# A change to a kernel

A Trainium2 kernel in Tile for eight cores. Each change is traced through the code before it is run; then its result is given, and at the end why.

## The inputs

From the reference program:

~~~python
kernel_name = 'mk_macaron_d1_jaxref_r8_86ccf9'
~~~

The reference program's inputs, by name, type and shape, before any split over the cores:

~~~text
L0_attn_hidden_states: bfloat16 [8, 256, 256]
L0_attn_Wq: bfloat16 [256, 256]
L0_attn_Wk: bfloat16 [256, 64]
L0_attn_Wv: bfloat16 [256, 64]
L0_attn_Wo: bfloat16 [256, 256]
L0_ffn_W_fc: bfloat16 [1024, 256]
L0_ffn_W_proj: bfloat16 [256, 1024]
~~~

## The kernel

This version passes the check below. Lines that stand in the diff are not repeated here, as marked.

~~~python
import numpy as np
from contextlib import ExitStack
import ml_dtypes
from concourse import bass, mybir
from concourse.masks import make_identity
BF = mybir.dt.bfloat16
F32 = mybir.dt.float32
ALU = mybir.AluOpType
ACTF = mybir.ActivationFunctionType
AX = mybir.AxisListType.X
ALL8 = ("core_a", "core_b", "hbm")
GROUPS = [list(range(8))]
EPS32 = float(np.finfo(np.float32).eps)
def input_shard_spec():
    return {
        "L0_attn_hidden_states": (ALL8, None, None),
        "L0_ffn_W_fc": (ALL8, None),
        "L0_ffn_W_proj": (None, ALL8),
    }
def rope_tables():
    freq = 1.0 / 10000.0 ** (np.arange(0, 8, 2, dtype=np.float32) / 8)
    ang = np.arange(256, dtype=np.float32)[None, :] * freq[:, None]
    cos, sin = np.cos(ang), np.sin(ang)
    tab = np.zeros((4, 32, 3, 256), np.float32)
    for e in range(8):
        c, s = cos[e // 2], sin[e // 2] * (1 if e % 2 else -1)
        tab[:, e, 0], tab[:, 16 + e, 0] = c, c
        tab[:, e, 1], tab[:, 16 + e, 1] = s, s
        tab[:, e, 2], tab[:, 16 + e, 2] = c, s
    tab[:, 8:16, 0] = 1.0
    tab[:, 8:16, 2] = 1.0
    return tab.reshape(128, 768).astype(ml_dtypes.bfloat16)
def kernel(tc, ins, outs):
    nc = tc.nc
    V, S, P, T = nc.vector, nc.scalar, nc.gpsimd, nc.tensor
    E = mybir.EngineType
    x_d, out = ins["L0_attn_hidden_states"], outs[0]
    table = nc.inline_tensor(rope_tables(), name="rope")
    with ExitStack() as es:
        one = es.enter_context(tc.sbuf_pool(name="one", bufs=1))
        mmp = es.enter_context(tc.psum_pool(name="mmp", bufs=4))
        yp = es.enter_context(tc.psum_pool(name="yp", bufs=2))
        tpp = es.enter_context(tc.psum_pool(name="tpp", bufs=1))
        wmp = es.enter_context(tc.psum_pool(name="wmp", bufs=1))
        def sb(shape, dt, name):
            return one.tile(shape, dt, name=name)
        wfc = sb([128, 256], BF, "wfc")
        wpj = sb([128, 2, 128], BF, "wpj")
        x_in = sb([128, 2, 256], BF, "x_in")
        wq = sb([128, 2, 256], BF, "wq")
        wk = sb([128, 2, 64], BF, "wk")
        wv = sb([128, 2, 64], BF, "wv")
        wo = sb([128, 2, 256], BF, "wo")
        tab = sb([128, 3, 256], BF, "tab")
        cp = lambda ap: ap.rearrange("(c p) n -> p c n", p=128)
        nc.sync.dma_start(out=wfc[:], in_=ins["L0_ffn_W_fc"][:, :])
        nc.scalar.dma_start(out=wpj[:], in_=cp(ins["L0_ffn_W_proj"]))
        nc.sync.dma_start(out=x_in[:], in_=cp(x_d[0]))
        nc.sync.dma_start(out=wq[:], in_=cp(ins["L0_attn_Wq"]))
        nc.sync.dma_start(out=wk[:], in_=cp(ins["L0_attn_Wk"]))
        nc.sync.dma_start(out=wo[:], in_=cp(ins["L0_attn_Wo"]))
        nc.sync.dma_start(out=tab[:], in_=table[:, :].rearrange("p (k s) -> p k s", k=3))
# ... lines 63 to 83 stand in the diff
        P.memset(vaug[:], 1.0)
        ev1 = sb([128, 8, 2, 128], BF, "ev1")
# ... lines 86 to 189 stand in the diff
            def relu(self, half, eng):
                dst = self.r1[:, 4 * half:4 * half + 4, :]
                if eng is S:
# ... lines 193 to 403 stand in the diff
~~~

## The check

Each version is built for the chip and then run in the instruction-level simulator with its race detector on. The run must end, and the outputs must be finite and agree with the reference within bounds. A version can fail by a data race, a semaphore race, a deadlock, NaN or inf, wrong values, a read of memory that it has not written, or a refusal by the build. The simulator fills memory that was never written with NaN and refuses most reads of bytes that still belong to an earlier tile. Tile gives a tile its slot at its first write; tiles of one tag take their slots in the order in which the code first writes them, while other ready work may be reordered; a deadlock over slots is found when the kernel is built. The race detector takes semaphore waits and drains, with what follows from them, as order. Queue order serves between TensorE's matmuls and transposes, except in the row-tile case below; on another engine it does not order a compute instruction's write after an earlier compute instruction's read, whatever the distance. It also counts as data races, when nothing orders them, two engines on one PSUM bank and 32-partition quadrant, reads included; two matmuls from different row tiles of one tiling mode into one bank and quadrant; and two Pool instructions in which different Q7 cores both read or both write the same 16 partitions, the cores being counted from each operand's start partition. A wait on an engine's compute instruction covers its earlier compute instructions. Most reads of SBUF or PSUM bytes last written under another tensor's name are refused, padding included.

## Change 1, to the kernel above

~~~diff
--- before.py
+++ after.py
@@ -63,21 +63,32 @@
         nc.sync.dma_start(out=wv[:], in_=cp(ins["L0_attn_Wv"]))
         es.enter_context(tc.manual_schedule(engines={E.PE, E.DVE, E.Activation, E.Pool}))
         S.preload_act_table_set("natural_log_exp_and_others")
-        warm = sb([128, 512], BF, "warm")
-        V.memset(warm[:], 0.0)
+        zero = sb([128, 512], BF, "zero")
+        V.memset(zero[:], 0.0)
         cst = sb([128, 3], F32, "cst")
         V.memset(cst[:, 0:1], 4.0 * EPS32)
         V.memset(cst[:, 1:2], 1e-5)
         V.memset(cst[:, 2:3], -0.5)
-        eps4, eps5, mhalf = cst[:, 0:1], cst[:, 1:2], cst[:, 2:3]
+        eps5 = cst[:, 1:2]
         wps = wmp.tile([128, 512], F32, name="wps")
         def keep_warm(n):
             for _ in range(n):
-                T.matmul(wps[:], lhsT=warm[:, 0:128], rhs=warm[:], start=True, stop=True)
+                T.matmul(wps[:], lhsT=zero[:, 0:128], rhs=zero[:], start=True, stop=True)
         ident = sb([128, 128], BF, "ident")
         make_identity(nc, ident[:])
+        ones = sb([128, 128], BF, "ones")
+        mean1 = sb([128, 128], BF, "mean1")
+        nmean = sb([128, 128], BF, "nmean")
+        nsq = sb([128, 128], BF, "nsq")
+        cen = sb([128, 128], BF, "cen")
+        V.memset(ones[:], 1.0)
+        V.memset(mean1[:], 1.0 / 256)
+        V.memset(nmean[:], -1.0 / 256)
+        V.memset(nsq[:], -1.0 / 128)
+        V.tensor_scalar(cen[:], ident[:], -1.0 / 256, None, op0=ALU.add)
         wqx = sb([128, 2, 4, 4, 32], BF, "wqx")
         wkx = sb([128, 2, 2, 4, 32], BF, "wkx")
+        wvc = sb([128, 2, 64], BF, "wvc")
         vaug = sb([128, 2, 4, 17], BF, "vaug")
         P.memset(wqx[:], 0.0)
         P.memset(wkx[:], 0.0)
@@ -86,104 +97,130 @@
         ev2 = sb([128, 8, 256], BF, "ev2")
         w1l = sb([128, 2, 128], BF, "w1l")
         w2l = sb([128, 256], BF, "w2l")
-        def transpose2(dst, src, eng):
-            tp = tpp.tile([128, 2, 128], BF, name="tp", tag="tp")
-            for c in range(2):
-                T.transpose(tp[:, c, :], src(c), ident[:])
+        def mm(shape, dt=F32):
+            return mmp.tile(shape, dt, name="mm", tag="mm")
+        def transpose2(dst, src, eng, w=128):
+            tp = mm([128, 2, w], BF)
+            for c in range(2):
+                T.transpose(tp[:, c, :], src(c), ident[0:w, 0:w])
             (S.copy if eng is S else V.tensor_copy)(dst, tp[:])
         class Tern:
             def __init__(self, w3, name):
                 self.w3 = w3
-                self.ab, self.sg, self.m, self.q = (sb([128, 4, 64], BF, f"{n}_{name}") for n in ("ab", "sg", "m", "q"))
-                self.tot, self.thr = sb([128, 4], F32, f"tot_{name}"), sb([128, 4], F32, f"thr_{name}")
+                self.sg, self.sw, self.m, self.q = (sb([128, 4, 64], BF, f"{n}_{name}") for n in ("sg", "sw", "m", "q"))
+                self.ab = sb([128, 4, 64], F32, f"ab_{name}")
+                self.tot = sb([128, 4], F32, f"tot_{name}")
                 self.sc = sb([128, 4], BF, f"sc_{name}")
             def act(self):
                 S.activation(self.sg[:], self.w3, ACTF.Sign)
-                S.activation(self.ab[:], self.w3, ACTF.Abs)
+                S.activation(self.ab[:], self.w3, ACTF.Abs, scale=512.0 / 257)
             def total(self):
                 V.tensor_reduce(self.tot[:], self.w3, axis=AX, op=ALU.add, apply_absolute_value=True)
             def scale(self):
                 V.tensor_scalar(self.sc[:], self.tot[:], 1.0 / 64, 1e-8, op0=ALU.mult, op1=ALU.max)
-            def thresh(self):
-                V.tensor_scalar(self.thr[:], self.sc[:], 257.0 / 512, None, op0=ALU.mult)
-            def signed(self):
-                V.tensor_tensor(self.sg[:], self.sg[:], self.sc[:].unsqueeze(2).to_broadcast([128, 4, 64]), op=ALU.mult)
+                self.scb = self.sc[:].unsqueeze(2).to_broadcast([128, 4, 64])
+                P.tensor_tensor(self.sw[:], self.sg[:], self.scb, op=ALU.mult)
             def mask(self):
-                V.tensor_tensor(self.m[:], self.ab[:], self.thr[:].unsqueeze(2).to_broadcast([128, 4, 64]), op=ALU.is_gt)
+                V.tensor_tensor(self.m[:], self.ab[:], self.scb, op=ALU.is_gt)
             def final(self):
-                V.tensor_tensor(self.q[:], self.m[:], self.sg[:], op=ALU.mult)
+                V.tensor_tensor(self.q[:], self.m[:], self.sw[:], op=ALU.mult)
         fc = Tern(wfc[:].rearrange("p (g e) -> p g e", g=4), "fc")
         pj = Tern(wpj[:].rearrange("p c (g e) -> p (c g) e", g=2), "pj")
         fcq = fc.q[:].rearrange("p g e -> p (g e)")
         pjq = pj.q[:].rearrange("p (c g) e -> p c (g e)", c=2)
-        keep_warm(6)
+        xcT = sb([128, 2, 2, 128], BF, "xcT")
+        xc = sb([128, 2, 256], BF, "xc")
+        dg = sb([128, 2, 128], BF, "dg")
+        class Ln1:
+            def __init__(self, ck):
+                self.ck = ck
+                self.st, self.mv = sb([128, 6], F32, f"st_{ck}"), sb([128, 2], F32, f"mv_{ck}")
+            def stats(self):
+                V.bn_stats(self.st[:], x_in[:, self.ck, :])
+            def aggr(self):
+                V.bn_aggr(self.mv[:], self.st[:])
+            def center(self):
+                V.tensor_scalar(xc[:, self.ck, :], x_in[:, self.ck, :], self.mv[:, 0:1], None, op0=ALU.subtract)
+            def floor(self):
+                ve, c4 = sb([128, 1], F32, f"ve_{self.ck}"), sb([128, 1], F32, f"c4_{self.ck}")
+                P.tensor_scalar(ve[:], self.mv[:, 1:2], 1e-5, None, op0=ALU.add)
+                P.tensor_tensor(c4[:], ve[:], ve[:], op=ALU.mult)
+                P.tensor_scalar(dg[:, self.ck, :], ident[:], c4[:], 1024 * EPS32, op0=ALU.mult, op1=ALU.mult)
+            def transp(self, eng):
+                transpose2(xcT[:, self.ck, :, :], lambda c: xc[:, self.ck, c * 128:(c + 1) * 128], eng)
+        ln = [Ln1(0), Ln1(1)]
+        keep_warm(8)
         fc.act()
-        pj.act()
         fc.total()
         fc.scale()
-        fc.thresh()
-        fc.signed()
         fc.mask()
         fc.final()
         transpose2(w1l[:], lambda c: fcq[:, c * 128:(c + 1) * 128], S)
+        pj.act()
+        ln[0].stats()
+        ln[0].aggr()
+        ln[0].center()
+        ln[0].transp(S)
         pj.total()
         pj.scale()
-        def stats(xa, name):
-            st, mv = sb([128, 6], F32, f"st_{name}"), sb([128, 2], F32, f"mv_{name}")
-            V.bn_stats(st[:], xa)
-            V.bn_aggr(mv[:], st[:])
-            return mv
-        def rstd(mv, name):
-            ln, rs = sb([128, 1], F32, f"ln_{name}"), sb([128, 1], F32, f"rs_{name}")
-            S.activation(ln[:], mv[:, 1:2], ACTF.Ln, bias=eps5)
-            S.activation(rs[:], ln[:], ACTF.Exp, scale=-0.5)
-            return rs
-        def normed(dst, xa, mv, rs):
-            V.tensor_scalar(dst, xa, mv[:, 0:1], rs[:], op0=ALU.subtract, op1=ALU.mult)
         with tc.collective(replica_groups=GROUPS, shared_outs=[ev1[:], ev2[:]], sems=2) as cc:
             a, b = cc.sems
             n1 = cc.remote_dma_broadcast_einops(ev1[:], w1l[:], remote_sem=a, repeat="R p c f -> S p R c f")
-            keep_warm(2)
-            pj.thresh()
-            pj.signed()
+            ln[1].stats()
             pj.mask()
             pj.final()
+            keep_warm(4)
             transpose2(w2l[:].rearrange("p (c d) -> p c d", c=2), lambda c: pjq[:, c, :], S)
             n2 = cc.remote_dma_broadcast_einops(ev2[:], w2l[:], remote_sem=b, repeat="R p f -> S p R f")
             cc.wait_inc(a, n1, acquire=[ev1[:]])
             cc.wait_inc(b, n2, acquire=[ev2[:]])
-        xT0 = sb([128, 2, 2, 128], BF, "xT0")
-        for ck in range(2):
-            mv = stats(x_in[:, ck, :], f"a{ck}")
-            rs = rstd(mv, f"a{ck}")
-            xn0 = sb([128, 256], BF, f"xn0_{ck}")
-            normed(xn0[:], x_in[:, ck, :], mv, rs)
-            transpose2(xT0[:, ck, :, :], lambda c: xn0[:, c * 128:(c + 1) * 128], S)
-        keep_warm(4)
-        for c in range(2):
-            src = wq[:, c, :].rearrange("p (g j e) -> p j g e", g=4, j=4)
-            P.tensor_copy(wqx[:, c, :, :, 0:16], src)
-            for par in range(2):
-                P.tensor_copy(wqx[:, c, :, :, 16 + par:24:2], src[:, :, :, 1 - par:8:2])
-            srk = wk[:, c, :].rearrange("p (g e) -> p g e", g=4)
-            P.tensor_copy(wkx[:, 0, c, :, 0:16], srk)
-            P.tensor_copy(wkx[:, 0, c, :, 16:24], srk[:, :, 0:8])
-            for par in range(2):
-                P.tensor_copy(wkx[:, 1, c, :, par:8:2], srk[:, :, 1 - par:8:2])
-                P.tensor_copy(wkx[:, 1, c, :, 16 + par:24:2], srk[:, :, 1 - par:8:2])
+        ln[1].aggr()
+        ln[1].center()
+        ln[1].transp(S)
+        ln[0].floor()
+        ln[1].floor()
+        cmp_ = mm([128, 384])
+        for w_, o_, n_ in ((wq, 0, 256), (wk, 256, 64), (wv, 320, 64)):
+            for c in range(2):
+                T.matmul(cmp_[:, o_:o_ + n_], lhsT=mean1[:], rhs=w_[:, c, :], start=c == 0, stop=c == 1)
+        cm = sb([128, 384], BF, "cm")
+        S.copy(cm[:], cmp_[:])
+        keep_warm(2)
+        cmq = cm[:, 0:256].rearrange("p (g j e) -> p j g e", g=4, j=4)
+        cmk = cm[:, 256:320].rearrange("p (g e) -> p g e", g=4)
+        def less(dst, src, m):
+            P.tensor_tensor(dst, src, m, op=ALU.subtract)
+        def prep_k():
+            for c in range(2):
+                srk = wk[:, c, :].rearrange("p (g e) -> p g e", g=4)
+                less(wkx[:, 0, c, :, 0:16], srk, cmk)
+                less(wkx[:, 0, c, :, 16:24], srk[:, :, 0:8], cmk[:, :, 0:8])
+                for par in range(2):
+                    less(wkx[:, 1, c, :, par:8:2], srk[:, :, 1 - par:8:2], cmk[:, :, 1 - par:8:2])
+                    less(wkx[:, 1, c, :, 16 + par:24:2], srk[:, :, 1 - par:8:2], cmk[:, :, 1 - par:8:2])
+        def prep_q():
+            for c in range(2):
+                src = wq[:, c, :].rearrange("p (g j e) -> p j g e", g=4, j=4)
+                less(wqx[:, c, :, :, 0:16], src, cmq)
+                for par in range(2):
+                    less(wqx[:, c, :, :, 16 + par:24:2], src[:, :, :, 1 - par:8:2], cmq[:, :, :, 1 - par:8:2])
+                less(wvc[:, c, :], wv[:, c, :], cm[:, 320:384])
+        prep_k()
+        prep_q()
         woc = sb([128, 2, 256], BF, "woc")
         wos = sb([128, 2], F32, "wos")
-        V.tensor_reduce(wos[:], wo[:], axis=AX, op=ALU.add)
-        V.tensor_scalar(wos[:], wos[:], 1.0 / 256, None, op0=ALU.mult)
-        for c in range(2):
-            V.tensor_scalar(woc[:, c, :], wo[:, c, :], wos[:, c:c + 1], None, op0=ALU.subtract)
+        def prep_o():
+            V.tensor_reduce(wos[:], wo[:], axis=AX, op=ALU.add)
+            V.tensor_scalar(wos[:], wos[:], 1.0 / 256, None, op0=ALU.mult)
+            for c in range(2):
+                V.tensor_scalar(woc[:, c, :], wo[:, c, :], wos[:, c:c + 1], None, op0=ALU.subtract)
         class Ffn:
-            def __init__(self, xT, name):
-                self.xT, self.name = xT, name
-                self.r1, self.h = sb([128, 8, 128], BF, f"r1_{name}"), sb([128, 8, 128], BF, f"h_{name}")
+            def __init__(self, xT, w, name):
+                self.xT, self.w, self.name = xT, w, name
+                self.r1, self.h, self.hh = (sb([128, 8, w], BF, f"{n}_{name}") for n in ("r1", "h", "hh"))
                 self.z = [None, None]
             def up(self, half):
-                z = self.z[half] = mmp.tile([128, 4, 128], F32, name="mm", tag="mm")
+                z = self.z[half] = mm([128, 4, self.w])
                 for r in range(4):
                     for c in range(2):
                         T.matmul(z[:, r, :], lhsT=ev1[:, 4 * half + r, c, :], rhs=self.xT[:, c, :], start=c == 0, stop=c == 1)
@@ -193,211 +230,282 @@
                     S.activation(dst, self.z[half][:], ACTF.Relu)
                 else:
                     V.tensor_scalar(dst, self.z[half][:], 0.0, None, op0=ALU.max)
-            def square(self, half):
+            def square(self, half, eng=None):
                 sl = slice(4 * half, 4 * half + 4)
-                V.tensor_tensor(self.h[:, sl, :], self.r1[:, sl, :], self.r1[:, sl, :], op=ALU.mult)
+                (eng or V).tensor_tensor(self.h[:, sl, :], self.r1[:, sl, :], self.r1[:, sl, :], op=ALU.mult)
+            def square2(self, half, eng):
+                sl = slice(4 * half, 4 * half + 4)
+                eng.tensor_tensor(self.hh[:, sl, :], self.h[:, sl, :], self.h[:, sl, :], op=ALU.mult)
+            def down_t(self, half):
+                if half == 0:
+                    self.y = yp.tile([128, 2, self.w], F32, name="y", tag="y")
+                    T.matmul(self.y[:], lhsT=zero[:, 0:128], rhs=zero[:, 0:2 * self.w], start=True, stop=False)
+                for r in range(4 * half, 4 * half + 4):
+                    for d in range(2):
+                        T.matmul(self.y[:, d, :], lhsT=ev2[:, r, d * 128:(d + 1) * 128], rhs=self.h[:, r, :],
+                                 start=False, stop=r == 7 and d == 1)
+            def power_t(self, half, ck):
+                if half == 0:
+                    self.ms = tpp.tile([128, self.w], F32, name="tp", tag="tp")
+                    T.matmul(self.ms[:], lhsT=ones[:], rhs=dg[:, ck, :], start=True, stop=False)
+                for r in range(4 * half, 4 * half + 4):
+                    T.matmul(self.ms[:], lhsT=ones[:], rhs=self.hh[:, r, :], start=False, stop=r == 7)
             def gram(self, half):
                 if half == 0:
-                    self.gm = tpp.tile([128, 128], F32, name="tp", tag="tp")
+                    self.gm = tpp.tile([self.w, self.w], F32, name="tp", tag="tp")
                 for r in range(4 * half, 4 * half + 4):
                     T.matmul(self.gm[:], lhsT=self.h[:, r, :], rhs=self.h[:, r, :], start=r == 0, stop=r == 7)
             def down(self, half):
                 if half == 0:
-                    self.y = yp.tile([128, 256], F32, name="y", tag="y")
+                    self.y = yp.tile([self.w, 256], F32, name="y", tag="y")
                 for r in range(4 * half, 4 * half + 4):
                     T.matmul(self.y[:], lhsT=self.h[:, r, :], rhs=ev2[:, r, :], start=r == 0, stop=r == 7)
-            def diag(self, scale=1.0):
-                junk, self.gd = sb([128, 128], BF, f"junk_{self.name}"), sb([128, 1], F32, f"gd_{self.name}")
-                V.scalar_tensor_tensor(junk[:], self.gm[:], scale, ident[:], op0=ALU.mult, op1=ALU.mult, accum_out=self.gd[:])
-                self.f = sb([128, 1], F32, f"f_{self.name}")
-            def factor_act(self, scale, bias):
-                ln = sb([128, 1], F32, f"fl_{self.name}")
-                S.activation(ln[:], self.gd[:], ACTF.Ln, scale=scale, bias=eps4)
-                if bias is None:
-                    S.activation(self.f[:], ln[:], ACTF.Exp, scale=-0.5)
-                else:
-                    S.activation(self.f[:], ln[:], ACTF.Exp, scale=-0.5, bias=bias)
-            def factor_pool(self, c4):
-                u = sb([128, 1], F32, f"u_{self.name}")
-                V.tensor_tensor(u[:], self.gd[:], c4[:], op=ALU.add)
-                P.tensor_tensor(self.f[:], u[:], mhalf, op=ALU.pow)
+            def floor(self, mv):
+                ve, self.c4 = sb([self.w, 1], F32, f"ve_{self.name}"), sb([self.w, 1], F32, f"c4_{self.name}")
+                V.tensor_scalar(ve[:], mv[:, 1:2], 1e-5, None, op0=ALU.add)
+                V.scalar_tensor_tensor(self.c4[:], ve[:], 4.0 * EPS32, ve[:], op0=ALU.mult, op1=ALU.mult)
+            def diag(self):
+                w = self.w
+                junk, self.gd = sb([w, w], BF, f"junk_{self.name}"), sb([w, 1], F32, f"gd_{self.name}")
+                V.scalar_tensor_tensor(junk[:], self.gm[:], 4.0 / 1024, ident[0:w, 0:w], op0=ALU.mult, op1=ALU.mult,
+                                       accum_out=self.gd[:])
+                self.f = sb([w, 1], F32, f"f_{self.name}")
+            def factor_act(self):
+                l = sb([self.w, 1], F32, f"fl_{self.name}")
+                S.activation(l[:], self.gd[:], ACTF.Ln, bias=self.c4[:])
+                S.activation(self.f[:], l[:], ACTF.Exp, scale=-0.5)
+            def factor_pool(self):
+                u = sb([self.w, 1], F32, f"u_{self.name}")
+                V.tensor_tensor(u[:], self.gd[:], self.c4[:], op=ALU.add)
+                P.tensor_tensor(self.f[:], u[:], cst[0:self.w, 2:3], op=ALU.pow)
             def add(self, dst, res):
                 V.scalar_tensor_tensor(dst, self.y[:], self.f[:], res, op0=ALU.mult, op1=ALU.add)
-        x1 = sb([128, 2, 256], F32, "x1")
-        x1c = sb([128, 2, 256], BF, "x1c")
-        x2 = sb([128, 2, 256], F32, "x2")
-        fin = sb([128, 2, 256], BF, "fin")
+        u1 = sb([128, 2, 2, 128], BF, "u1")
+        x1T = sb([128, 2, 2, 128], BF, "x1T")
         xnT = sb([128, 2, 2, 128], BF, "xnT")
         ksb = sb([128, 2, 128], BF, "ksb")
-        qsb = sb([128, 2, 4, 128], BF, "qsb")
-        f1 = [Ffn(xT0[:, ck, :, :], f"1{ck}") for ck in range(2)]
-        def ln2_a(ck):
-            f1[ck].add(x1[:, ck, :], x_in[:, ck, :])
-            return stats(x1[:, ck, :], f"b{ck}")
-        def ln2_b(ck, mv, rs):
-            xn = sb([128, 256], BF, f"xn_{ck}")
-            normed(xn[:], x1[:, ck, :], mv, rs)
-            transpose2(xnT[:, ck, :, :], lambda c: xn[:, c * 128:(c + 1) * 128], S)
+        qsb = sb([128, 4, 256], BF, "qsb")
+        f1 = [Ffn(xcT[:, ck, :, :], 128, f"1{ck}") for ck in range(2)]
+        def row_pow(ps, name, scale, bias):
+            l, f = sb([128, 128], F32, f"rl_{name}"), sb([128, 128], BF, f"rf_{name}")
+            if bias is None:
+                S.activation(l[:], ps, ACTF.Ln, scale=scale)
+            else:
+                S.activation(l[:], ps, ACTF.Ln, scale=scale, bias=bias)
+            S.activation(f[:], l[:], ACTF.Exp, scale=-0.5)
+            return f[:].unsqueeze(1).to_broadcast([128, 2, 128])
+        def residual(ck):
+            F = row_pow(f1[ck].ms[:], f"f{ck}", 4.0 / 1024, None)
+            V.tensor_tensor(u1[:, ck, :, :], f1[ck].y[:], F, op=ALU.mult)
+            V.tensor_tensor(x1T[:, ck, :, :], u1[:, ck, :, :], xcT[:, ck, :, :], op=ALU.add)
+        def ln2(ck):
+            sq, m2 = sb([128, 2, 128], BF, f"sq_{ck}"), sb([128, 128], BF, f"m2_{ck}")
+            mps, eps = mm([128, 128]), mm([128, 128])
+            for c in range(2):
+                T.matmul(mps[:], lhsT=mean1[:], rhs=x1T[:, ck, c, :], start=c == 0, stop=c == 1)
+            V.tensor_tensor(sq[:], x1T[:, ck, :, :], x1T[:, ck, :, :], op=ALU.mult)
+            S.activation(m2[:], mps[:], ACTF.Square)
+            for c in range(2):
+                T.matmul(eps[:], lhsT=mean1[:], rhs=sq[:, c, :], start=c == 0, stop=False)
+            T.matmul(eps[:], lhsT=nsq[:], rhs=m2[:], start=False, stop=True)
+            R = row_pow(eps[:], f"n{ck}", 1.0, eps5)
+            V.tensor_tensor(xnT[:, ck, :, :], x1T[:, ck, :, :], R, op=ALU.mult)
         kps, qps = [None, None], [None, None]
         def kqv(ck):
-            kps[ck] = mmp.tile([128, 2, 128], F32, name="mm", tag="mm")
+            kps[ck] = mm([128, 2, 128])
             for ab in range(2):
                 for c in range(2):
                     T.matmul(kps[ck][:, ab, :], lhsT=wkx[:, ab, c, :, :], rhs=xnT[:, ck, c, :], start=c == 0, stop=c == 1)
-            qps[ck] = mmp.tile([128, 4, 128], F32, name="mm", tag="mm")
+            qps[ck] = mm([128, 4, 128])
             for j in range(4):
                 for c in range(2):
                     T.matmul(qps[ck][:, j, :], lhsT=wqx[:, c, j, :, :], rhs=xnT[:, ck, c, :], start=c == 0, stop=c == 1)
             vps = tpp.tile([128, 64], F32, name="tp", tag="tp")
             for c in range(2):
-                T.matmul(vps[:], lhsT=xnT[:, ck, c, :], rhs=wv[:, c, :], start=c == 0, stop=c == 1)
-            S.copy(vaug[:, ck, :, 0:16], vps[:].rearrange("p (g e) -> p g e", g=4))
-        def rope(ck):
+                T.matmul(vps[:], lhsT=xnT[:, ck, c, :], rhs=wvc[:, c, :], start=c == 0, stop=c == 1)
+            return vps
+        def rope_k(ck):
             tok = slice(ck * 128, (ck + 1) * 128)
             ktmp = sb([128, 2, 128], BF, f"ktmp_{ck}")
             V.tensor_tensor(ktmp[:], kps[ck][:], tab[:, 0:2, tok], op=ALU.mult)
             V.tensor_tensor(ksb[:, ck, :], ktmp[:, 0, :], ktmp[:, 1, :], op=ALU.add)
-            V.tensor_tensor(qsb[:, ck, :, :], qps[ck][:], tab[:, 2:3, tok].to_broadcast([128, 4, 128]), op=ALU.mult)
-        pt = sb([128, 2, 2, 4, 512], BF, "pt")
-        def score(sc, tch, g):
-            sps = mmp.tile([128, 512], F32, name="mm", tag="mm")
-            T.matmul(sps[:], lhsT=ksb[32 * g:32 * g + 32, tch, :], rhs=qsb[32 * g:32 * g + 32, sc, :, :], start=True, stop=True)
-            S.activation(pt[:, sc, tch, g, :], sps[:], ACTF.Exp, scale=0.25)
-        o = [None, None]
-        def pv(sc, g):
+        def rope_q(ck):
+            tok = slice(ck * 128, (ck + 1) * 128)
+            V.tensor_tensor(qsb[:, :, tok], qps[ck][:], tab[:, 2:3, tok].to_broadcast([128, 4, 128]), op=ALU.mult)
+        def put_v(ck, vps, eng):
+            (S.copy if eng is S else V.tensor_copy)(vaug[:, ck, :, 0:16], vps[:].rearrange("p (g e) -> p g e", g=4))
+        CH = [(0, 128), (128, 64), (192, 64)]
+        pt = [sb([128, 2, 4, 4, w], BF, f"pt_{i}") for i, (_, w) in enumerate(CH)]
+        def unit(i, tch, u):
+            s0, w = CH[i]
+            n = 128 // w
+            sps = mm([128, n, 4, w])
+            for k in range(n):
+                g = n * u + k
+                T.matmul(sps[:, k, :, :], lhsT=ksb[32 * g:32 * g + 32, tch, :], rhs=qsb[32 * g:32 * g + 32, :, s0:s0 + w],
+                         start=True, stop=True)
+            S.activation(pt[i][:, tch, n * u:n * u + n, :, :], sps[:], ACTF.Exp, scale=0.25)
+        o = [None] * 3
+        onT, x2T, x2, every, fin = ([None] * 3 for _ in range(5))
+        for i, (_, w) in enumerate(CH):
+            onT[i], x2T[i] = sb([128, 2, w], BF, f"onT_{i}"), sb([128, 2, w], BF, f"x2T_{i}")
+            x2[i], fin[i] = sb([w, 256], F32, f"x2_{i}"), sb([w, 256], BF, f"fin_{i}")
+            every[i] = sb([w, 8, 256], BF, f"every_{i}")
+        f2 = [Ffn(x2T[i][:], w, f"2{i}") for i, (_, w) in enumerate(CH)]
+        def pv(i, g):
             if g == 0:
-                o[sc] = yp.tile([128, 16, 17], F32, name="y", tag="y")
+                o[i] = yp.tile([CH[i][1], 16, 17], F32, name="y", tag="y")
             for j in range(4):
                 for tch in range(2):
-                    T.matmul(o[sc][:, 4 * g + j, :], lhsT=pt[:, sc, tch, g, j * 128:(j + 1) * 128],
-                             rhs=vaug[:, tch, g, :], start=tch == 0, stop=tch == 1)
-        onT = [None, None]
-        def norm_o(sc):
-            rec, on = sb([128, 16], F32, f"rec_{sc}"), sb([128, 16, 16], BF, f"on_{sc}")
-            onT[sc] = sb([128, 2, 128], BF, f"onT_{sc}")
-            V.reciprocal(rec[:], o[sc][:, :, 16])
-            V.tensor_tensor(on[:], o[sc][:, :, 0:16], rec[:].unsqueeze(2).to_broadcast([128, 16, 16]), op=ALU.mult)
+                    T.matmul(o[i][:, 4 * g + j, :], lhsT=pt[i][:, tch, g, j, :], rhs=vaug[:, tch, g, :],
+                             start=tch == 0, stop=tch == 1)
+        def norm_o(i):
+            w = CH[i][1]
+            rec, on = sb([w, 16], F32, f"rec_{i}"), sb([w, 16, 16], BF, f"on_{i}")
+            V.reciprocal(rec[:], o[i][:, :, 16])
+            V.tensor_tensor(on[:], o[i][:, :, 0:16], rec[:].unsqueeze(2).to_broadcast([w, 16, 16]), op=ALU.mult)
             onf = on[:].rearrange("p h e -> p (h e)")
-            transpose2(onT[sc][:], lambda c: onf[:, c * 128:(c + 1) * 128], V)
-        x2cT = [sb([128, 2, 128], BF, f"x2cT_{sc}") for sc in range(2)]
-        def proj_o(sc):
-            xp = tpp.tile([128, 2, 128], F32, name="tp", tag="tp")
+            transpose2(onT[i][:], lambda c: onf[:, c * 128:(c + 1) * 128], V, w)
+        def proj_t(i, eng):
+            s0, w = CH[i]
+            ck, l0 = s0 // 128, s0 % 128
+            xp = mm([128, 2, w])
             for d in range(2):
-                dd = slice(d * 128, (d + 1) * 128)
-                T.matmul(xp[:, d, :], lhsT=x1c[:, sc, dd], rhs=ident[:], start=True, stop=False)
                 for c in range(2):
-                    T.matmul(xp[:, d, :], lhsT=woc[:, c, dd], rhs=onT[sc][:, c, :], start=False, stop=c == 1)
-            V.tensor_copy(x2cT[sc][:], xp[:])
-            y2 = yp.tile([128, 256], F32, name="y", tag="y")
-            for c in range(2):
-                T.matmul(y2[:], lhsT=onT[sc][:, c, :], rhs=wo[:, c, :], start=c == 0, stop=c == 1)
+                    T.matmul(xp[:, d, :], lhsT=(cen if c == d else nmean)[:], rhs=x1T[:, ck, c, l0:l0 + w], start=c == 0, stop=False)
+                for c in range(2):
+                    T.matmul(xp[:, d, :], lhsT=woc[:, c, d * 128:(d + 1) * 128], rhs=onT[i][:, c, :], start=False, stop=c == 1)
+            (S.copy if eng is S else V.tensor_copy)(x2T[i][:], xp[:])
+        def proj(i):
+            s0, w = CH[i]
+            ck, l0 = s0 // 128, s0 % 128
+            y2 = yp.tile([w, 256], F32, name="y", tag="y")
+            T.matmul(y2[:], lhsT=ident[:, l0:l0 + w], rhs=x_in[:, ck, :], start=True, stop=False)
+            for c in range(2):
+                T.matmul(y2[:, c * 128:(c + 1) * 128], lhsT=u1[:, ck, c, l0:l0 + w], rhs=ident[:], start=False, stop=False)
+            for c in range(2):
+                T.matmul(y2[:], lhsT=onT[i][:, c, :], rhs=wo[:, c, :], start=False, stop=c == 1)
             return y2
-        f2 = [Ffn(x2cT[sc], f"2{sc}") for sc in range(2)]
+        def stats2(i, y2):
+            st, mv = sb([CH[i][1], 6], F32, f"st2_{i}"), sb([CH[i][1], 2], F32, f"mv2_{i}")
+            V.bn_stats(st[:], y2[:])
+            V.bn_aggr(mv[:], st[:])
+            f2[i].floor(mv)
+        def evac(i, y2, eng):
+            (S.copy if eng is S else V.tensor_copy)(x2[i][:], y2[:])
         for ck in range(2):
             for half in range(2):
                 f1[ck].up(half)
         for ck in range(2):
             for half in range(2):
                 f1[ck].relu(half, S)
-                f1[ck].square(half)
-        f1[0].down(0)
-        f1[0].gram(0)
-        f1[0].gram(1)
-        f1[0].down(1)
-        f1[0].diag()
-        f1[0].factor_act(4.0 / 1024, None)
-        f1[1].down(0)
-        mv0 = ln2_a(0)
-        rs0 = rstd(mv0, "b0")
-        f1[1].gram(0)
-        f1[1].gram(1)
-        f1[1].down(1)
-        ln2_b(0, mv0, rs0)
-        f1[1].diag()
-        f1[1].factor_act(4.0 / 1024, None)
-        kqv(0)
-        keep_warm(2)
-        mv1 = ln2_a(1)
-        rs1 = rstd(mv1, "b1")
-        rope(0)
-        ln2_b(1, mv1, rs1)
+        for ck in range(2):
+            f1[ck].square(0)
+            f1[ck].square2(0, P)
+            f1[ck].square(1)
+            f1[ck].square2(1, V)
+        f1[0].down_t(0)
+        f1[0].down_t(1)
+        f1[0].power_t(0, 0)
+        f1[0].power_t(1, 0)
+        residual(0)
+        f1[1].down_t(0)
+        f1[1].down_t(1)
+        ln2(0)
+        f1[1].power_t(0, 1)
+        f1[1].power_t(1, 1)
+        vps = kqv(0)
+        residual(1)
+        rope_k(0)
+        rope_q(0)
+        put_v(0, vps, S)
+        ln2(1)
         for g in range(4):
-            score(0, 0, g)
-        V.tensor_scalar(x1c[:, 0, :], x1[:, 0, :], mv0[:, 0:1], None, op0=ALU.subtract)
-        kqv(1)
-        rope(1)
-        V.tensor_scalar(x1c[:, 1, :], x1[:, 1, :], mv1[:, 0:1], None, op0=ALU.subtract)
+            unit(0, 0, g)
+        vps = kqv(1)
+        rope_k(1)
+        rope_q(1)
+        put_v(1, vps, V)
+        prep_o()
         for g in range(4):
-            score(0, 1, g)
-            keep_warm(1)
-        score(1, 0, 0)
+            unit(0, 1, g)
+        unit(1, 0, 0)
         pv(0, 0)
+        unit(1, 0, 1)
         pv(0, 1)
-        score(1, 0, 1)
         pv(0, 2)
+        unit(1, 1, 0)
         pv(0, 3)
-        keep_warm(1)
         norm_o(0)
-        score(1, 0, 2)
-        keep_warm(1)
-        y2 = proj_o(0)
-        score(1, 0, 3)
-        V.tensor_tensor(x2[:, 0, :], y2[:], x1[:, 0, :], op=ALU.add)
-        def floor4(mv, name):
-            ve, c4 = sb([128, 1], F32, f"ve_{name}"), sb([128, 1], F32, f"c4_{name}")
-            V.tensor_scalar(ve[:], mv[:, 1:2], 1e-5, None, op0=ALU.add)
-            V.scalar_tensor_tensor(c4[:], ve[:], 4.0 * EPS32, ve[:], op0=ALU.mult, op1=ALU.mult)
-            return c4
+        unit(1, 1, 1)
+        proj_t(0, V)
+        y2 = proj(0)
+        stats2(0, y2)
+        evac(0, y2, V)
+        unit(2, 0, 0)
         f2[0].up(0)
         f2[0].relu(0, V)
-        score(1, 1, 0)
+        f2[0].square(0)
+        unit(2, 0, 1)
         f2[0].up(1)
-        f2[0].square(0)
         f2[0].relu(1, V)
         f2[0].square(1)
+        unit(2, 1, 0)
+        for g in range(4):
+            pv(1, g)
+        norm_o(1)
         f2[0].down(0)
         f2[0].gram(0)
-        score(1, 1, 1)
-        mv = stats(x2[:, 0, :], "c0")
-        c4 = floor4(mv, "c0")
+        unit(2, 1, 1)
+        f2[0].down(1)
         f2[0].gram(1)
-        f2[0].down(1)
-        score(1, 1, 2)
-        f2[0].diag(4.0 / 1024)
-        f2[0].factor_pool(c4)
-        f2[0].add(fin[:, 0, :], x2[:, 0, :])
-        score(1, 1, 3)
-        keep_warm(1)
-        every = [sb([128, 8, 256], BF, f"every{c}") for c in range(2)]
-        with tc.collective(replica_groups=GROUPS, shared_outs=[e[:] for e in every], sems=2) as cc:
-            n = cc.remote_dma_broadcast_einops(every[0][:], fin[:, 0, :], remote_sem=cc.sems[0], repeat="R p f -> S p R f")
+        f2[0].diag()
+        f2[0].factor_pool()
+        f2[0].add(fin[0][:], x2[0][:])
+        def send(cc, i):
+            return cc.remote_dma_broadcast_einops(every[i][:], fin[i][:], remote_sem=cc.sems[i], repeat="R p f -> S p R f")
+        with tc.collective(replica_groups=GROUPS, shared_outs=[e[:] for e in every], sems=3) as cc:
+            ns = [send(cc, 0)]
+            proj_t(1, V)
+            y2 = proj(1)
+            stats2(1, y2)
+            evac(1, y2, S)
+            f2[1].up(0)
+            f2[1].relu(0, S)
+            f2[1].up(1)
+            f2[1].relu(1, S)
+            f2[1].square(0)
+            f2[1].square(1)
             for g in range(4):
-                pv(1, g)
-            norm_o(1)
-            keep_warm(2)
-            y2 = proj_o(1)
-            f2[1].up(0)
-            f2[1].up(1)
-            f2[1].relu(0, S)
-            f2[1].relu(1, S)
-            V.tensor_tensor(x2[:, 1, :], y2[:], x1[:, 1, :], op=ALU.add)
-            mv = stats(x2[:, 1, :], "c1")
-            ai, asq, lna = (sb([128, 1], F32, f"{n_}_c1") for n_ in ("ai", "asq", "lna"))
-            f2[1].square(0)
-            V.tensor_scalar(ai[:], mv[:, 1:2], 1e-5, None, op0=ALU.add)
-            V.reciprocal(ai[:], ai[:])
-            f2[1].square(1)
-            V.scalar_tensor_tensor(asq[:], ai[:], 4.0 / 1024, ai[:], op0=ALU.mult, op1=ALU.mult)
-            S.activation(lna[:], ai[:], ACTF.Ln)
+                pv(2, g)
+            norm_o(2)
             f2[1].down(0)
             f2[1].gram(0)
             f2[1].gram(1)
             f2[1].down(1)
             f2[1].diag()
-            f2[1].factor_act(asq[:], lna[:])
-            f2[1].add(fin[:, 1, :], x2[:, 1, :])
-            m = cc.remote_dma_broadcast_einops(every[1][:], fin[:, 1, :], remote_sem=cc.sems[1], repeat="R p f -> S p R f")
-            cc.wait_inc(cc.sems[0], n, acquire=[every[0][:]])
-            cc.wait_inc(cc.sems[1], m, acquire=[every[1][:]])
-        for c in range(2):
-            nc.sync.dma_start(out=out[:, c * 128:(c + 1) * 128, :].rearrange("r p d -> p r d"), in_=every[c][:])
+            f2[1].factor_act()
+            f2[1].add(fin[1][:], x2[1][:])
+            ns.append(send(cc, 1))
+            proj_t(2, V)
+            y2 = proj(2)
+            f2[2].up(0)
+            f2[2].up(1)
+            f2[2].relu(0, S)
+            f2[2].relu(1, V)
+            stats2(2, y2)
+            evac(2, y2, S)
+            f2[2].square(0)
+            f2[2].square(1)
+            f2[2].down(0)
+            f2[2].gram(0)
+            f2[2].gram(1)
+            f2[2].down(1)
+            f2[2].diag()
+            f2[2].factor_act()
+            f2[2].add(fin[2][:], x2[2][:])
+            ns.append(send(cc, 2))
+            for i in range(3):
+                cc.wait_inc(cc.sems[i], ns[i], acquire=[every[i][:]])
+        for i, (s0, w) in enumerate(CH):
+            nc.sync.dma_start(out=out[:, s0:s0 + w, :].rearrange("r p d -> p r d"), in_=every[i][:])
~~~

### Trace

1. Hunks in diff order.
- Setup: `warm` becomes `zero`; new constants `ones`, `mean1`, `nmean`, `nsq` and `cen`, and a new tile `wvc`, all SBUF.
- Quantiser and first LN: `transpose2` moves from tag `tp` to tag `mm` and takes a width. `Tern` scales `ab` and multiplies on Pool. `Ln1` centres `x_in` into `xc` and builds `dg`.
- Projections: weights get column means subtracted, through `cmp_` (tag `mm`) and `less` on Pool.
- `Ffn`: width `w`, with `hh`, `down_t` (tag `y`) and `power_t` (tag `tp`).
- Attention: `CH = [(0, 128), (128, 64), (192, 64)]`; `score` becomes `unit`, which packs `n = 128 // w` groups into one `mm` tile. `proj_o` splits into `proj_t` and `proj`.
- Tail: three sends, `sems=3`, three stores.

2. Bank count: mmp 4 + yp 2 + tpp 1 + wmp 1 = 8, as before. `mm([128, 4, 128])` is 512 fp32 = 2048 bytes, and `sps` for w=64 is [128,2,4,64] = 512 fp32 = 2048 bytes. Each fills one bank and none overflows.

3. Constants: who writes them before use? `zero`, `ones`, `mean1`, `nmean` and `nsq` each get a `V.memset`. `cen` comes from `ident`, which `make_identity` writes just above. `cst[:, 2:3]` keeps its memset and feeds `cst[0:self.w, 2:3]`. `wkx` and `wqx` keep their zeroing memsets before `less` fills slices. `vaug` keeps its memset to 1.0, so column 16 is written. No unwritten read here.

4. Tag `mm`, 4 slots, under a per-engine code order. Does a first write need a slot whose reader stands later? Tiles 1 to 5 are three transposes (w1l, ln0, w2l), then ln1 and `cmp_`, each copied by ScalarE right after. Tiles 6 to 9 are the four `z` of f1: tile 9 takes the slot of tile 5, whose `S.copy(cm[:], cmp_[:])` is earlier. Tiles 10 and 11 (`mps`, `eps`) follow the relus. Tiles 12 and 13 (`kps`, `qps`) are read by `rope_k(0)`, `rope_q(0)` before tile 16, the first `unit(0, 0, 0)`. Tiles 20 and 21 come after the first four exponentials. The middle and the tail keep each reader ahead of the fourth next writer.

5. Tag `tp`, one slot. `f1[1].power_t` writes `ms`, then `kqv(0)` writes `vps`, yet `residual(1)` reads `ms` only after `kqv(0)` in the code. Is this a cycle? `row_pow` reads `ms` on ScalarE with `ACTF.Ln`; it needs only the `power_t(1, 1)` matmuls, which precede `kqv(0)` on TensorE. ScalarE's earlier work, the Exp of `ln2(0)`, needs only `eps`, written earlier still. TensorE waits at `vps`, ScalarE passes, and the slot is freed: no cycle. `put_v(0, vps, S)` then frees it for `kqv(1)`, and `diag` frees each `gm`.

6. Tag `y`, two slots. First writes: f1[0].y, f1[1].y, o[0], y2(0), o[1], f2[0].y, y2(1), o[2], f2[1].y, y2(2), f2[2].y. Each second predecessor's reader (`residual`, `norm_o`, `evac` and `stats2`, `add`) is earlier in the code: o[1] after `norm_o(0)`, f2[0].y after `evac(0, y2, V)`, y2(2) after `norm_o(2)`. All are served.

7. Accumulation bits. The Trainium skill's PSUM page says that a start clears the bits of the whole 2 KiB bank on the quadrants written. In `down_t` one zero matmul starts all 256 columns, then every other has `start=False`: safe. In `proj`, `y2[:]` starts once over 256 columns and the half-width matmuls accumulate: safe. In `up`, `kqv`, `pv` and `proj_t` each column group finishes before the next starts, so clearing bits costs nothing.

8. Values. `ms` = ones·`dg` + sum of `hh`. `dg` holds 1024·EPS32·ve² on the diagonal, and scale 4/1024 gives 4·EPS32·ve², matching the floor of the second FFN. `eps` adds 2·128 terms of sq/256, less 128·m2/128 = mean²: the variance. Ln's arguments are positive with their floors. Nothing points to NaN.

9. `unit`, chunk 0: w=128, n=1, one matmul per `sps`, with `lhsT=ksb[32 * g:32 * g + 32, tch, :]`. Each row group g gets its own `mm` tile, hence its own bank, as `score` did.

10. `unit`, chunk 1: w=64, n=2. `unit(1, 0, 0)` runs k=0 with g=0 (partitions 0–31) into `sps[:, 0, :, :]`, bytes 0–1023, and k=1 with g=1 (partitions 32–63) into `sps[:, 1, :, :]`, bytes 1024–2047. Both outputs cover 128 partitions, so all four quadrants of the same bank. `unit(1, 0, 1)` does it with g=2 and g=3.

11. Are these different row tiles? K=32 starting at 32g, M=128: the row tile follows the operands' start partition, so (0,0) and (32,0) in one tiling mode. The tensor engine page has matmuls of distinct row groups running concurrently. The PSUM page says different row tiles may not write one bank × quadrant at once, that it is up to software to synchronise them, and that such writes of one tiling mode raise a collision at four or more fp32 columns.

12. Does any line order the pair? The two `T.matmul` calls are consecutive in the `for k in range(n)` loop. Both have `start=True`, and the first reader, `S.activation(pt[i][...], sps[:], ACTF.Exp, ...)`, comes after both. No other engine stands between. Tile leaves TensorE pairs to queue order, which the stated check refuses across row tiles. Unordered conflict stands, certain on every schedule. It recurs for chunk 2 and for `tch` 1.

13. Remaining places. Transposes with w=64 use `ident[0:w, 0:w]` at partition 0, and both sit in row tile 0. Pool operands are all SBUF: `less` reads `cm`, not `cmp_`, so no PSUM reaches Pool. `accum_out` goes to fp32 `gd`. Sends: three semaphores, one per chunk, each waited with its own count. `every[i]` is [w, 8, 256], matching `fin[i]` repeated 8 times. Stores cover tokens 0–127, 128–191 and 192–255. Nothing earlier is refused on the printed lines.

14. Ranking: the build appears clean, and the earlier phases close on values and slots. The row-tile conflict in `unit(1, 0, 0)` is deterministic and is met before the tail. The forecast is that the race detector reports two matmuls of different row tiles in one PSUM bank, a data race.

Verdict before the run: it fails with a data race (chance of passing: 4 in 100).

### Result

The version failed with a data race.

~~~text
concourse.bass_interp.WorkerRaceCondition: Worker process crashed during simulation: 1 (exit code 1), 2 (exit code 1), 3 (exit code 1), 4 (exit code 1), 5 (exit code 1), 6 (exit code 1), 7 (exit code 1), 8 (exit code 1)
Worker 1 raised bass_rust.PsumBankConflict: PSUM bank conflict (core 0): PE WRITE(mm_538) and the earlier PE WRITE(mm_538) both use PSUM bank 1, partitions 0-31, and nothing orders them: the earlier instruction is PE instruction #318 and engine PE is only synchronized with PE instructions through #310. PSUM collision: two Tensor Engine matmuls from different row tiles (stationary operands at SBUF partitions 0 and 32, tiling mode 32x128) write the same PSUM bank quadrant (partitions 0-127 and 0-127) without ordering. The PE array runs different row tiles of one tiling mode concurrently; on trn2 [cut]
Prior Instruction I-539 :  PE Matmult wait:S[Activation_88]>=29 out=[dt.float32@mm_538_set:[[512, 128], [1, 256]]] in=[dt.bfloat16@qsb_284_set+128:[[1024, 32], [256, 4], [1, 64]], dt.bfloat16@ksb_283_set:[[256, 32], [1, 128]]] start_tensor_calc=True stop_tensor_calc=True tile_size=(32, 128) tile_position=(0, 0) ldweights=False  layer=timed_kernel
Current Instruction I-540 :  PE Matmult out=[dt.float32@mm_538_set+256:[[512, 128], [1, 256]]] in=[dt.bfloat16@qsb_284_set+32896:[[1024, 32], [256, 4], [1, 64]], dt.bfloat16@ksb_283_set+8192:[[256, 32], [1, 128]]] start_tensor_calc=True stop_tensor_calc=True tile_size=(32, 128) tile_position=(32, 0) ldweights=False  update:S[PE_88]+=2 layer=timed_kernel
Prior Instruction Traceback:
File "kernel.py", line 432, in kernel
unit(1, 0, 0)
File "kernel.py", line 345, in unit
T.matmul(sps[:, k, :, :], lhsT=ksb[32 * g:32 * g + 32, tch, :], rhs=qsb[32 * g:32 * g + 32, :, s0:s0 + w],
~~~

## Trying a fix

Steps 10 to 12 found this: I-539 and I-540 in `unit(1, 0, 0)` use tile positions (0, 0) and (32, 0), both writing `mm_538`, bank 1. Each packed bank needs one row group; pairing both `tch` values of one `g` supplies that, keeping one exponential per full bank.

~~~diff
--- before.py
+++ after.py
@@ -341,9 +341,9 @@
             n = 128 // w
             sps = mm([128, n, 4, w])
+            g, t0 = (u, tch) if n == 1 else (2 * tch + u, 0)
             for k in range(n):
-                g = n * u + k
-                T.matmul(sps[:, k, :, :], lhsT=ksb[32 * g:32 * g + 32, tch, :], rhs=qsb[32 * g:32 * g + 32, :, s0:s0 + w],
+                T.matmul(sps[:, k, :, :], lhsT=ksb[32 * g:32 * g + 32, t0 + k, :], rhs=qsb[32 * g:32 * g + 32, :, s0:s0 + w],
                          start=True, stop=True)
-            S.activation(pt[i][:, tch, n * u:n * u + n, :, :], sps[:], ACTF.Exp, scale=0.25)
+            S.activation(pt[i][:, t0:t0 + n, g, :, :], sps[:], ACTF.Exp, scale=0.25)
         o = [None] * 3
         onT, x2T, x2, every, fin = ([None] * 3 for _ in range(5))
~~~

Both matmuls of a packed tile now use one row tile, so queue order serves. The four calls per 64-wide chunk map to `g` 0 to 3 and fill both `tch` planes before `pv` reads them. `rope_k(1)` and `rope_q(1)` precede these calls, so both key chunks are ready. Tile counts and slots stay unchanged. The remaining risk is a fault in the tail that the first run never reached, such as the 64-partition sends or values; none shows in the code. Chance of passing: 85 in 100.

The patched version passed the check.

The run confirms that both matmuls of a packed bank may share one row tile, and that the tail's sends, slots and values hold in the check; the patched version was not run on a chip. It cures the fault and adds no wait. Each bank gives up the overlap of two row groups, while the packing into 64-wide chunks stays. The printed lines show no other place to mend.

## Why change 1 failed

The deciding rule is in the check and on the Trainium skill's PSUM page: different row tiles of one tiling mode may not write one bank and quadrant unordered, and queue order does not help. Before the change, `score` gave each group its own bank.

The fault is real on trn2: that page measured error 1004 for such writes at four or more fp32 columns, and here there are 256 each.

The trace in hindsight. Step 12 decided it, on the tiles found in steps 10 and 11. Recounted and holding: 2·4·64 = 512 fp32 = 2048 bytes, halves of 1024 bytes; mmp 4 + yp 2 + tpp 1 + wmp 1 = 8 banks; the `mm` order, 5 tiles then four `z`, then 10 to 13, first `unit` at 16. Step 8 rests partly on algebra, and step 4 covers the tail only in summary. The patched version leaves the slot order of tags `mm`, `tp` and `y` and the accumulation as they were, and its pass shows that they and the values hold in the check.

To carry over. When several matmuls of one tiling mode with K = 32 or 64 write one PSUM bank, check the start partition of each stationary operand: those sharing a bank and quadrant must share a row tile or be ordered by a wait or an explicit drain.
